# A change to a kernel

A Trainium2 kernel in raw Bass. Each change is traced through the code before it is run; then its result is given, and at the end why.

## The inputs

From the reference program:

~~~python
kernel_name = 'mk_recurrent_d1_jaxref_r8_9edaf7'
_drawn_inputs = setup_inputs
def setup_inputs(seed: int=0):
    np.random.seed(seed)
    _w = jnp.asarray
    def _L0_attn_setup():
        import jax, jax.numpy as jnp
        import numpy as np
        import math
        B, S, D = (1, 256, 512)
        H, KV, HD = (32, 8, 128)
        GROUPS = H // KV
        SYS_LEN, IMG_LEN = (35, 72)
        ENH, SUP = (1.5, 0.5)
        ROPE_BASE = 10000.0
        def _rope_cos_sin(seq_len, dtype):
            inv_freq = 1.0 / ROPE_BASE ** (jnp.arange(0, HD, 2, dtype=jnp.float32) / HD)
            pos = jnp.arange(seq_len, dtype=jnp.float32)
            freqs = pos[:, None] * inv_freq[None, :]
            emb = jnp.concatenate([freqs, freqs], axis=-1)
            return (jnp.cos(emb).astype(dtype), jnp.sin(emb).astype(dtype))
        def _rotate_half(x):
            x1, x2 = (x[..., :HD // 2], x[..., HD // 2:])
            return jnp.concatenate([-x2, x1], axis=-1)
        key = jax.random.key(seed)
        ks = jax.random.split(key, 5)
        scale = 0.02
        return {'hidden_states': jax.random.normal(ks[0], (B, S, D), dtype=jnp.float32), 'wq': jax.random.normal(ks[1], (H * HD, D), dtype=jnp.float32) * scale, 'wk': jax.random.normal(ks[2], (KV * HD, D), dtype=jnp.float32) * scale, 'wv': jax.random.normal(ks[3], (KV * HD, D), dtype=jnp.float32) * scale, 'wo': jax.random.normal(ks[4], (D, H * HD), dtype=jnp.float32) * scale}
    _L0_attn_in = _L0_attn_setup()
    def _L0_ffn_setup():
        import jax, jax.numpy as jnp
        import numpy as np
        LORA_SCALE = 16.0 / jnp.sqrt(16.0)
        TOP_K = 2
        key = jax.random.key(seed)
        k1, k2, k3, k4 = jax.random.split(key, 4)
        B_, S, D, O, E, R = (4, 256, 512, 512, 4, 16)
        x = jax.random.normal(k1, (B_, S, D), dtype=jnp.float32)
        router_w = jax.random.normal(k2, (E, D), dtype=jnp.float32) * 0.02
        A = jax.random.normal(k3, (E, R, D), dtype=jnp.float32) * 0.02
        B = jax.random.normal(k4, (O,), dtype=jnp.float32)
        B = jax.random.normal(k4, (E, O, R), dtype=jnp.float32) * 0.02
        return {'x': x, 'router_w': router_w, 'A': A, 'B': B}
    _L0_ffn_in = _L0_ffn_setup()
    _d = {'L0_attn_hidden_states': _L0_attn_in['hidden_states'], 'L0_attn_wq': _L0_attn_in['wq'], 'L0_attn_wk': _L0_attn_in['wk'], 'L0_attn_wv': _L0_attn_in['wv'], 'L0_attn_wo': _L0_attn_in['wo'], 'L0_ffn_router_w': _L0_ffn_in['router_w'], 'L0_ffn_A': _L0_ffn_in['A'], 'L0_ffn_B': _L0_ffn_in['B']}
    _x0 = _d['L0_attn_hidden_states']
    _d['L0_attn_hidden_states'] = jax.random.normal(jax.random.fold_in(jax.random.key(seed), 1), (8, 256, 512), dtype=_x0.dtype)
    del _x0
    return _d
def setup_inputs(seed=0):
    import zlib
    import numpy as np
    out = dict(_drawn_inputs(seed))
    spreads = {}
    factors = {'L0_attn_wq': 8.0,
     'L0_attn_wk': 8.0,
     'L0_attn_wv': 8.0,
     'L0_attn_wo': 8.0,
     'L0_ffn_router_w': 8.0,
     'L0_ffn_A': 8.0,
     'L0_ffn_B': 8.0}
    for name, (base, spread) in spreads.items():
        noise = np.random.default_rng([zlib.crc32(name.encode()), seed]).standard_normal(out[name].shape)
        drawn = base * np.exp(spread * noise) if base else spread * noise
        out[name] = jnp.asarray(drawn.astype(out[name].dtype))
    for name, factor in factors.items():
        out[name] = (out[name] * factor).astype(out[name].dtype)
    return out
~~~

## The kernel

This version passes the check below. Parts that the changes do not touch are left out, as marked.

~~~python
from contextlib import ExitStack
import numpy as np
import concourse.bass as bass
from concourse import mybir
F32 = mybir.dt.float32
F32R = mybir.dt.float32r
ALU = mybir.AluOpType
ACT = mybir.ActivationFunctionType
AX = mybir.AxisListType
P = 128
BATCHES, SEQ, DM = 8, 256, 512
HEADS, KV_HEADS, HD = 32, 8, 128
GROUP = HEADS // KV_HEADS
EXPERTS, RANK = 4, 16
# ... lines 15 to 18 left out
TOKENS = BATCHES * SEQ
TILES = TOKENS // P
BLOCK = 2 * SEQ
BLOCKS = TOKENS // BLOCK
BLOCK_TILES = BLOCK // P
UNITS = KV_HEADS * BLOCKS
# ... lines 25 to 28 left out
WK, WQ, WV, WO = 0, 1, 5, 6
CHUNKS = 10
AR = EXPERTS * RANK + EXPERTS
ER = EXPERTS * RANK
T_COSQ, T_SINQ, T_COSK, T_SINK, T_MASK, T_RATIO, T_IDENT = 0, 256, 512, 768, 1024, 1280, 1408
# ... lines 34 to 40 stand in the diff
LAST = UNITS - 1
def loop(eng, first, end, body):
    with eng.Fori(first, end) as i:
        body(i)
def build(nc, x, w_seq, a_r, b_t, tables, out):
# ... lines 46 to 49 left out
    with ctx:
# ... lines 51 to 86 left out
        v_hi = sb("v_hi", [P, BLOCK_TILES, HD], F32R)
        v_lo = sb("v_lo", [P, BLOCK_TILES, HD], F32R)
# ... lines 89 to 92 left out
        v_T = sb("v_T", [P, BLOCK])
# ... lines 94 to 107 left out
        ident = tab[:, T_IDENT:T_IDENT + P]
        bank_a = pb("bank_a", [P, 512])
        bank_b = pb("bank_b", [P, 512])
        pair = [pb("pair0", [P, 2, 512]), pb("pair1", [P, 2, 512])]
        pv_ps = pb("pv_ps", [P, 512])
        o_ps = pb("o_ps", [P, 512])
# ... lines 114 to 132 left out
        xlo_done = sem("xlo_done")
# ... lines 134 to 147 left out
        proj_done = [sem(f"proj_done_{k}") for k in KINDS + ["v"]]
        vt_ps = sem("vt_ps")
        rot_done = [sem(f"rot_done_{k}") for k in KINDS]
        sin_done = [sem(f"sin_done_{k}") for k in KINDS]
        cos_done = [sem(f"cos_done_{k}") for k in KINDS]
        sum_done = [sem(f"sum_done_{k}") for k in KINDS]
        qhi_done = [sem(f"qhi_done_{k}") for k in KINDS]
        q_ready = [sem(f"q_ready_{k}") for k in KINDS]
        vT_done = sem("vT_done")
        vhi_done = sem("vhi_done")
        v_ready = sem("v_ready")
# ... lines 159 to 165 left out
        probs_ready = sem("probs_ready")
        pT_ps = sem("pT_ps")
        pThi_done = sem("pThi_done")
        pT_ready = sem("pT_ready")
        pv_done = sem("pv_done")
        attnhi_done = sem("attnhi_done")
        attn_ready = sem("attn_ready")
        o_done = sem("o_done")
        y_added = sem("y_added")
# ... lines 175 to 178 left out
        X_FIRST = 2 * BLOCK_TILES
        SIDE_X = TILES - X_FIRST
        THROUGH = ("x", "ar", "mt", "gt", "d")
        steps = [("x", t) for t in range(X_FIRST, TILES)]
        for b in range(BLOCKS):
            steps += [("ar", b), ("mt", b)]
# ... lines 185 to 201 stand in the diff
            if uses > SIDE_X:
                eng.wait_ge(side_out, uses - SIDE_X)
            elif uses:
                eng.wait_ge(xlo_done, X_FIRST + uses)
        silu_at = {i: before + 1 - SIDE_X for what, i, before in side_plan.values() if what == "d"}
        last_d = max(at for at, (what, _, _) in side_plan.items() if what == "d")
# ... lines 208 to 210 left out
        def is_unit(u, n):
            return isinstance(u, int) and u == n
        def value(eng, v):
            return v if isinstance(v, int) else eng.snap(v)
# ... lines 215 to 221 stand in the diff
                sp.dma_start(x_sb[:, t, :], x_t[t, :, :]).then_inc(x0_in[t], 16)
            for c in range(len(landing)):
                sp.dma_start(landing[c], w_seq[c, :, :]).then_inc(land_in[c], 16)
# ... lines 225 to 231 left out
            def load_chunk(g, c):
                before = (c - 2) % CHUNKS
# ... lines 234 to 269 left out
        def _(pool):
# ... lines 271 to 274 left out
            def inverse_std(b, t=None):
                s = slice(BLOCK_TILES * b, BLOCK_TILES * (b + 1)) if t is None else slice(t, t + 1)
                n = BLOCK_TILES if t is None else 1
                pool.wait_ge(vareps_done, BLOCK_TILES + b if t is None else t + 1)
                nc.gpsimd.tensor_tensor(rstd[:, s], meanvar[:, s, 1], minus_half[:, 0:n], ALU.pow).then_inc(rstd_done, 1)
# ... lines 280 to 287 left out
            def first_low(c):
                pool.wait_ge(whi_done, c + 1)
                nc.gpsimd.tensor_tensor(w_lo[:, c, :], landing[c], w_hi[:, c, :].bitcast(F32), ALU.subtract)\
                    .then_inc(w_ready[c], 1)
# ... lines 292 to 297 left out
            def add_residual(t, s):
                y = y_sum[:, t, :]
                pool.wait_ge(y_gated, t + 1)
                nc.gpsimd.tensor_tensor(y, y, xg[s][0], ALU.add).then_inc(y_final, 1)
            for t in range(BLOCK_TILES):
                inverse_std(0, t)
            for c in range(WQ + 2):
                first_low(c)
            inverse_std(1)
# ... lines 307 to 377 stand in the diff
                    mm = nc.tensor.matmul(dst, w(a, c), xs[:, c, bass.ds(x0, BLOCK)], start=(c == 0 and n == 0),
                                          stop=(c == DC - 1 and n == 2))
            return mm
        def turn_x(t, bank):
            nc.tensor.wait_ge(norm_done, t + 1)
            for c in range(DC):
                mm = nc.tensor.transpose(bank[:, c * P:(c + 1) * P], x_sb[:, t, c * P:(c + 1) * P], ident)
            mm.then_inc(xpose_done, 1)
        def pe_side(u, j, p):
            side = side_at(u, j, p)
            if side is None:
                return
            pe = nc.tensor
# ... lines 391 to 397 stand in the diff
            t0 = BLOCK_TILES * i
            if what == "x":
                if before == 0:
                    pe.wait_ge(xlo_done, X_FIRST)
# ... lines 402 to 412 left out
            elif what == "gt":
# ... lines 414 to 416 left out
                for t in range(BLOCK_TILES):
                    mm = nc.tensor.transpose(o_ps[0:ER, t * P:(t + 1) * P], mid[:, t0 + t, 0:ER], ident)
# ... lines 419 to 423 left out
        def project(kind, bank, chunk, x0, weights):
            nc.tensor.wait_ge(w_ready[chunk], weights)
            three_pass(bank[:, :], lambda w, c: (w_hi, w_lo)[w][:, chunk, c * P:(c + 1) * P], x0)\
# ... lines 427 to 433 stand in the diff
            k0, k1 = slice(SEQ * b, SEQ * b + P), slice(SEQ * b, SEQ * b + SEQ)
            late = slice(SEQ * b + P, SEQ * b + SEQ)
            for h in range(2):
# ... lines 437 to 440 left out
                for n, (a, k) in enumerate(((q_hi, k_hi), (q_hi, k_lo), (q_lo, k_hi))):
                    mm = nc.tensor.matmul(ps[:, h, 2 * P:], a[:, head, late], k[:, k1], start=(n == 0), stop=(n == 2))
            mm.then_inc(scores_done, 1)
        def turn_probs(j):
            ps = pair[j % 2]
            for h in range(2):
                for s in range(ROWS // P):
                    mm = nc.tensor.transpose(ps[:, h, s * P:(s + 1) * P], probs[:, j % 2, h, s * P:(s + 1) * P], ident)
            mm.then_inc(pT_ps, 1)
        def prob_value(j):
# ... lines 451 to 454 left out
            for i, (dst, v, kb, p, c) in enumerate(parts):
                mm = nc.tensor.matmul(dst, v[:, 2 * b + kb, :], p[:, :, c:c + (P if kb else SEQ)], start=(i == 0), stop=(i == 5))
            mm.then_inc(pv_done, 1)
        def output_heads(b, t, bank, heads, weights=None):
            rows = slice(SEQ * b + P * t, SEQ * b + P * (t + 1))
            for h in heads:
                if weights is not None:
                    nc.tensor.wait_ge(w_ready[WO + h], weights)
                for i, (a, w) in enumerate(((attn_hi, w_hi), (attn_hi, w_lo), (attn_lo, w_hi))):
# ... lines 464 to 532 stand in the diff
            def keep_clock(columns, times):
                for _ in range(times):
                    nc.tensor.matmul(o_ps[:, 0:columns], ident, tab[:, 0:columns], start=True, stop=True)
# ... lines 536 to 539 left out
            keep_clock(512, 1)
            pe.wait_ge(xlo_done, BLOCK_TILES)
            project(K, bank_a, WK, 0, 1)
# ... lines 543 to 568 stand in the diff
            pe_unit(LAST)
            n = 4 * UNITS
            for t in range(2):
                output_heads(1, t, (bank_a, bank_b)[t], range(0, 2))
            pe.wait_ge(attn_ready, n)
            for t in range(2):
                output_heads(1, t, (bank_a, bank_b)[t], range(2, GROUP)).then_inc(o_done, 1)
# ... lines 576 to 579 left out
        def store_silu(t):
            nc.scalar.wait_ge(side_out, silu_at[t])
            nc.scalar.dma_start(g_dram[t, :, :], silu[:, t % 2, :]).then_inc(gate_out[t % 2], 16)
        def act_side(u, j, p):
# ... lines 584 to 617 left out
        def q_high(kind, count, used):
            act = nc.scalar
            act.wait_ge(sum_done[kind], count)
            if used is not None:
                act.wait_ge(scores_done, used)
            nc.scalar.activation(q_hi[:, kind - H0, :], cosx[:, BUF[kind], :], ACT.Copy).then_inc(qhi_done[kind], 1)
        def k_high(count, used):
            act = nc.scalar
            act.wait_ge(sum_done[K], count)
            if used is not None:
                act.wait_ge(scores_done, used)
            nc.scalar.activation(k_hi, k_full[:, :], ACT.Copy).then_inc(qhi_done[K], 1)
        def copy_vT(count, before_count):
            act = nc.scalar
# ... lines 632 to 644 stand in the diff
            nc.scalar.activation(probs[:, j % 2, :, 0:P], pair[j % 2][:, :, P:2 * P], ACT.Copy).then_inc(hilo_done, 1)
        def exponents(j, done):
            act = nc.scalar
            act.wait_ge(masked_done, done)
# ... lines 649 to 655 left out
        def normalise_rows(j, done):
# ... lines 657 to 664 left out
        def rows_high(j, done, before):
            act = nc.scalar
            act.wait_ge(pT_ps, done)
            if before is not None:
                act.wait_ge(pv_done, before)
            nc.scalar.activation(pT_hi[:, :, :], pair[j % 2][:, :, 0:ROWS], ACT.Copy).then_inc(pThi_done, 1)
        def attn_high(j, done, old):
            act = nc.scalar
            act.wait_ge(pv_done, done)
            if old is not None:
                act.wait_ge(o_done, old)
# ... lines 676 to 723 stand in the diff
            nc.scalar.dma_start(bT, b_t).then_inc(bT_in, 16)
            def first_high(c):
                nc.scalar.wait_ge(land_in[c], 16)
                nc.scalar.activation(w_hi[:, c, :], landing[c], ACT.Copy).then_inc(whi_done, 1)
            for t in range(BLOCK_TILES - 1):
                x_high(t, first_banks[t])
            first_high(WK)
            x_high(BLOCK_TILES - 1, first_banks[BLOCK_TILES - 1])
# ... lines 732 to 760 stand in the diff
            act_unit(LAST)
        def statistics(tiles, count):
            dve = nc.vector
            for t in tiles:
                ins = nc.vector.bn_stats(stats[:, t % BLOCK_TILES, :], x_sb[:, t, :])
            ins.then_inc(stat_done, 1)
            dve.wait_ge(stat_done, count)
# ... lines 768 to 778 left out
        def block_statistics(b):
            nc.vector.wait_ge(x_in[b], 16)
            statistics(range(BLOCK_TILES * b, BLOCK_TILES * (b + 1)), BLOCK_TILES + b)
        def block_normalise(b):
            normalise(range(BLOCK_TILES * b, BLOCK_TILES * (b + 1)), BLOCK_TILES + b)
# ... lines 784 to 845 left out
        def route_weigh():
# ... lines 847 to 853 left out
            for e in range(EXPERTS):
                m = mid[:, :, RANK * e:RANK * (e + 1)]
                ins = tt(m, m, gate[:, :, e].unsqueeze(2).to_broadcast([P, TILES, RANK]), ALU.mult)
            ins.then_inc(gm_done, 1)
        def cos_product(kind, bank, count, old=None, old_count=None):
# ... lines 859 to 865 stand in the diff
                                    ALU.mult).then_inc(cos_done[kind], 1)
        def rotate(kind, count):
            nc.vector.wait_ge(sin_done[kind], count)
            nc.vector.wait_ge(cos_done[kind], count)
            dst = k_full[:, :] if kind == K else cosx[:, BUF[kind], :]
            nc.vector.tensor_tensor(dst, cosx[:, BUF[kind], :], rot[:, BUF[kind], :], ALU.add)\
                .then_inc(sum_done[kind], 1)
        def q_low(kind, count):
            nc.vector.wait_ge(qhi_done[kind], count)
            h = kind - H0
            nc.vector.tensor_tensor(q_lo[:, h, :], cosx[:, BUF[kind], :], q_hi[:, h, :].bitcast(F32), ALU.subtract)\
                .then_inc(q_ready[kind], 1)
        def k_low(count):
            nc.vector.wait_ge(qhi_done[K], count)
# ... lines 880 to 886 stand in the diff
            s = (slice(None), slice(2 * (j % 2), 2 * (j % 2) + 2), slice(SEQ * (j // 2), SEQ * (j // 2 + 1)))
            nc.vector.tensor_tensor(attn_lo[s], pv_ps[:, :].rearrange("p (h q) -> p h q", h=2),
                                    attn_hi[s].bitcast(F32), ALU.subtract).then_inc(attn_ready, 1)
        def rows_low(j, done):
            nc.vector.wait_ge(pThi_done, done)
            nc.vector.tensor_tensor(pT_lo[:, :, :], pair[j % 2][:, :, 0:ROWS], pT_hi[:, :, :].bitcast(F32),
                                    ALU.subtract).then_inc(pT_ready, 1)
        def mask_rows(j, done):
# ... lines 895 to 914 left out
        def row_inverse(done):
            nc.vector.wait_ge(exp_done, done)
            nc.vector.reciprocal(row_inv[:, :], row_sum[:, :]).then_inc(inv_done, 1)
        def add_tile(tile, done, start=False, final=None, bank=o_ps, xg_set=None, tail=False):
# ... lines 919 to 927 left out
            dve.wait_ge(y_added, done)
            dve.wait_ge(xg_in[xg_set], value(dve, 32 * (final // 2 + 1)) if xg_set < 2 else 32)
            nc.vector.tensor_tensor(y, y, xg[xg_set][1], ALU.mult).then_inc(y_gated, 1)
            if tail:
# ... lines 932 to 995 stand in the diff
                dve.wait_ge(x0_in[t], 16)
                statistics([t], t + 1)
# ... lines 998 to 1004 left out
            cos_product(K, bank_a, 1)
            block_normalise(1)
            cos_product(H0, bank_b, 1)
# ... lines 1008 to 1036 stand in the diff
                add_tile(t, n - 1 + i, final=t, bank=(bank_a, bank_b)[i], xg_set=2 * i, tail=True)
def kernel(**inputs):
    import concourse.bacc as bacc
# ... lines 1040 to 1047 left out
    ar = np.concatenate([np.asarray(inputs["L0_ffn_A"]).reshape(EXPERTS * RANK, DM),
# ... lines 1049 to 1070 left out
~~~

## The check

Each version is built for the chip and then run in the instruction-level simulator with its race detector on. The run must end, and the outputs must be finite and agree with the reference within bounds. A version can fail by a data race, a semaphore race, a deadlock, NaN or inf, wrong values, a read of memory that it has not written, or a refusal by the build. The simulator fills memory that was never written with NaN and refuses most reads of bytes that still belong to an earlier tile.

## Change 1, to the kernel above

~~~diff
--- before.py
+++ after.py
@@ -34,7 +34,7 @@
 T_COLS = 1536
 K, H0, H1, H2, H3 = range(5)
 KINDS = ["k", "h0", "h1", "h2", "h3"]
-BUF = {K: 0, H0: 1, H1: 0, H2: 1, H3: 0}
+BUF = {K: 0, H0: 1, H1: 1, H2: 0, H3: 1}
 V = 5
 WRITTEN = 7
 FINAL = UNITS - BLOCKS
@@ -185,17 +185,17 @@
         steps += [("route", 0), ("exp", 0), ("route", 1)]
         for b in range(BLOCKS):
             steps += [("gt", b)] + [("d", BLOCK_TILES * b + t) for t in range(BLOCK_TILES)]
-        places = [(0, 1, 3), (0, 2, 0), (0, 2, 3), (0, 3, 0), (0, 3, 3), (1, 0, 0), (1, 0, 3), (1, 1, 0)]
-        places += [(1, 2, 3), (1, 3, 0), (1, 3, 3), (2, 0, 0), (2, 0, 3), (2, 1, 0), (2, 1, 3), (2, 2, 0)]
-        places += [(2, 2, 1), (2, 2, 2), (2, 2, 3)]
-        later = [(u, j, p) for u in range(2, WRITTEN) for j in range(4) for p in (0, 3)]
-        places += [at for at in later if at >= (2, 3, 0)][:20]
+        free = [(u, j, p) for u in range(WRITTEN) for j in (1, 2) for p in range(4)]
+        places = [at for at in free if at <= (0, 2, 1)] + [at for at in free if (1, 1, 0) <= at]
+        places = places[:6] + [at for at in places[6:] if at[2] != 3][:len(steps) - 6]
         assert len(places) == len(steps)
         side_plan, through_ps = {}, 0
         for place, (what, i) in zip(places, steps):
             side_plan[place] = (what, i, through_ps)
             through_ps += what in THROUGH
-        assert all(at < (3, 2, 0) for at, (what, _, _) in side_plan.items() if what in ("x", "ar", "mt", "route", "exp"))
+        assert all(at < (3, 3, 0) for at, (what, _, _) in side_plan.items() if what in ("x", "ar", "mt", "route", "exp"))
+        assert all(at < (0, 2, 2) for at, (what, i, _) in side_plan.items() if what == "x" and i < X_FIRST + BLOCK_TILES)
+        assert all(at < (1, 2, 2) for at, (what, _, _) in side_plan.items() if what == "x")
         def side_uses(u, j, p):
             return sum(1 for at, (what, _, _) in side_plan.items() if at < (u, j, p) and what in THROUGH)
         def wait_side(eng, uses):
@@ -215,7 +215,7 @@
         def slots(eng, u):
             return {c: value(eng, 4 * u + c) for c in range(-2, 8)}
         def units(eng, u):
-            return [value(eng, u + c) if c else u for c in range(3)]
+            return [value(eng, u + c) if c else u for c in range(4)]
         @block.sync
         def _(sp):
             for t in range(BLOCK_TILES):
@@ -307,71 +307,69 @@
             first_low(WQ + 2)
             pool.wait_ge(tables_in, 16)
             sin_product(K, 1)
+            first_low(WV)
+            sin_product(H0, 1)
             first_low(WQ + 3)
-            sin_product(H0, 1)
-            first_low(WV)
             sin_product(H1, 1)
             sin_product(H2, 1)
+            inverse_std(2)
             sin_product(H3, 1)
+            sin_product(K, 2)
+            inverse_std(3)
+            sin_product(H0, 2)
             def group(g, g_next):
                 first = is_unit(g, 0)
                 u0 = value(pool, 4 * g)
+                old = None if g_next is None else value(pool, u0 + 4)
                 for i in range(BLOCKS):
-                    last = g_next is None and i == BLOCKS - 1
-                    ahead = None if last else value(pool, u0 + i + 2)
-                    used = None if last else value(pool, u0 + i + 2)
-                    for j in range(4):
-                        if g_next is None and 4 * i + j > 2:
-                            add_residual(4 * i + j - 3, (4 * i + j - 3) % 2)
-                        if j == 0 and not last:
-                            sin_product(K, ahead)
-                        if j == 0 and i == 0 and first:
-                            inverse_std(2)
-                        if j == 1:
-                            if i == 0 and not first:
-                                pool.wait_ge(o_done, value(pool, 4 * u0))
-                                split(g, WO)
-                            if not last:
-                                sin_product(H0, ahead)
-                            if i == 0 and not first:
-                                split(g, WO + 1)
-                            if not last:
-                                sin_product(H1, ahead)
-                            if i == 0 and first:
-                                inverse_std(3)
-                                split(g, WO)
-                                split(g, WO + 1)
-                        if j == 2:
-                            if i == 0:
-                                split(g, WO + 2)
-                            if not last:
-                                sin_product(H2, ahead)
-                            if i == 0:
-                                split(g, WO + 3)
-                            if not last:
-                                sin_product(H3, ahead)
-                        if g_next is None:
-                            continue
-                        if (i, j) == (2, 1):
-                            pool.wait_ge(proj_done[K], used)
-                            split(g_next, WK)
-                            pool.wait_ge(proj_done[H0], used)
-                            split(g_next, WQ)
-                        elif (i, j) == (2, 2):
-                            pool.wait_ge(proj_done[H1], used)
-                            split(g_next, WQ + 1)
-                        elif (i, j) == (2, 3):
-                            pool.wait_ge(proj_done[H2], used)
-                            split(g_next, WQ + 2)
-                            pool.wait_ge(proj_done[H3], used)
-                            split(g_next, WQ + 3)
-                        elif (i, j) == (3, 0):
-                            pool.wait_ge(proj_done[V], value(pool, u0 + i + 1))
-                            split(g_next, WV)
+                    c2 = None if g_next is None and i == 3 else value(pool, u0 + i + 2)
+                    c3 = None if g_next is None and i >= 2 else value(pool, u0 + i + 3)
+                    if g_next is not None and i == 2:
+                        split(g_next, WQ)
+                    if g_next is None and i > 0:
+                        add_residual(4 * i - 2, 0)
+                        add_residual(4 * i - 1, 1)
+                    if i == 0:
+                        if not first:
+                            pool.wait_ge(o_done, value(pool, 4 * u0))
+                        split(g, WO)
+                        split(g, WO + 1)
+                    if c2 is not None:
+                        sin_product(H1, c2)
+                    if i == 0:
+                        split(g, WO + 2)
+                    if c2 is not None:
+                        sin_product(H2, c2)
+                    if i == 0:
+                        split(g, WO + 3)
+                    if c2 is not None:
+                        sin_product(H3, c2)
+                    if g_next is not None and i == 2:
+                        pool.wait_ge(proj_done[H1], old)
+                        split(g_next, WQ + 1)
+                    if c3 is not None:
+                        sin_product(K, c3)
+                    if c3 is not None:
+                        sin_product(H0, c3)
+                    if g_next is not None and i == 1:
+                        pool.wait_ge(proj_done[K], old)
+                        split(g_next, WK)
+                        pool.wait_ge(proj_done[H0], old)
+                    if g_next is not None and i == 2:
+                        pool.wait_ge(proj_done[H2], old)
+                        split(g_next, WQ + 2)
+                        pool.wait_ge(proj_done[H3], old)
+                        split(g_next, WQ + 3)
+                        pool.wait_ge(proj_done[V], old)
+                        split(g_next, WV)
+                    if g_next is None:
+                        add_residual(4 * i, 0)
+                        if i < 3:
+                            add_residual(4 * i + 1, 1)
             group(0, 1)
             loop(pool, 1, KV_HEADS - 1, lambda g: group(g, pool.snap(g + 1)))
             group(KV_HEADS - 1, None)
-            add_residual(TILES - 3, (TILES - 3) % 2)
+            add_residual(TILES - 3, 1)
         def three_pass(dst, w, x0):
             for c in range(DC):
                 for n, (a, xs) in enumerate(((0, xT_hi), (0, xT_lo), (1, xT_hi))):
@@ -391,7 +389,7 @@
             what, i, before = side
             if what not in THROUGH:
                 return
-            tiles = max(0, 4 * u + j - 2 + (p == 3))
+            tiles = 4 * u
             if tiles:
                 pe.wait_ge(y_added, tiles)
             wait_side(pe, before)
@@ -427,7 +425,7 @@
                 .then_inc(proj_done[kind], 1)
         def turn_v():
             for t in range(BLOCK_TILES):
-                mm = nc.tensor.transpose(bank_b[:, t * P:(t + 1) * P], v_T[:, t * P:(t + 1) * P], ident)
+                mm = nc.tensor.transpose(bank_a[:, t * P:(t + 1) * P], v_T[:, t * P:(t + 1) * P], ident)
             mm.then_inc(vt_ps, 1)
         def scores(j):
             b, hp, ps = j // 2, j % 2, pair[j % 2]
@@ -464,69 +462,99 @@
                     mm = nc.tensor.matmul(bank[:, :], a[:, h, rows], w[:, WO + h, :], start=(h == 0 and i == 0),
                                           stop=(h == GROUP - 1 and i == 2))
             return mm
+        def bank_free(kind, count):
+            nc.tensor.wait_ge(rot_done[kind], count)
+            nc.tensor.wait_ge(cos_done[kind], count)
+        def next_scores(j, done, kinds, count):
+            nc.tensor.wait_ge(pT_ready, done)
+            for kind in kinds:
+                nc.tensor.wait_ge(q_ready[kind], count)
+            scores(j)
+        def output_tile(b, t, attn, before, weights=None, uses=0):
+            pe = nc.tensor
+            if uses:
+                wait_side(pe, uses)
+            pe.wait_ge(attn_ready, attn)
+            if before is not None:
+                pe.wait_ge(y_added, before)
+            output_heads(b, t, o_ps, range(GROUP), weights=weights).then_inc(o_done, 1)
         def pe_unit(u):
             pe = nc.tensor
-            last = is_unit(u, LAST)
-            c0, c1, c2 = units(pe, u)
+            first, last, ahead = is_unit(u, 0), is_unit(u, LAST), not (is_unit(u, LAST) or is_unit(u, LAST - 1))
+            c0, c1, c2, c3 = units(pe, u)
             n4 = slots(pe, u)
-            x_next = value(pe, ((u + 1) % BLOCKS) * BLOCK)
-            w_own = value(pe, u // BLOCKS + 1)
-            w_next = value(pe, (u + 1) // BLOCKS + 1)
-            for j in range(4):
-                n = n4[j]
-                pe.wait_ge(probs_ready, n4[j + 1])
-                turn_probs(j)
-                pe_side(u, j, 0)
-                if not last:
-                    if j == 0:
-                        if isinstance(u, int) and u < BLOCKS - 1:
-                            pe.wait_ge(xlo_done, BLOCK_TILES * (u + 2))
-                        pe.wait_ge(cos_done[H3], c1)
-                        project(K, bank_a, WK, x_next, w_next)
-                    elif j == 1:
-                        pe.wait_ge(cos_done[K], c2)
-                        project(H1, bank_a, WQ + 1, x_next, w_next)
-                    elif j == 2:
-                        pe.wait_ge(cos_done[H1], c2)
-                        project(H3, bank_a, WQ + 3, x_next, w_next)
-                    else:
-                        pe.wait_ge(cos_done[H2], c2)
-                        project(V, bank_b, WV, x_next, w_next)
-                pe_side(u, j, 1)
-                pe.wait_ge(pT_ready, n4[j + 1])
-                if j < 2 or not last:
-                    if j == 2:
-                        for kind in (K, H0, H1):
-                            pe.wait_ge(q_ready[kind], c2)
-                    elif j == 3:
-                        for kind in (H2, H3):
-                            pe.wait_ge(q_ready[kind], c2)
-                    scores((j + 2) % 4)
-                if j == 0:
-                    pe.wait_ge(v_ready, c1)
-                if not (is_unit(u, 0) and j == 0):
-                    pe.wait_ge(attn_ready, n)
-                prob_value(j)
-                pe_side(u, j, 2)
-                if not (is_unit(u, 0) and j < 2):
-                    if isinstance(u, int) and u < WRITTEN:
-                        wait_side(pe, side_uses(u, j, 3))
-                    b, t = ((j - 2) % 4) // 2, j % 2
-                    pe.wait_ge(attn_ready, n4[j - t])
-                    if not (is_unit(u, 0) and j == 2):
-                        pe.wait_ge(y_added, n4[j - 2])
-                    output_heads(b, t, o_ps, range(GROUP), weights=w_own if j == 2 else None).then_inc(o_done, 1)
-                if not last:
-                    if j == 0:
-                        pe.wait_ge(v_ready, c1)
-                        project(H0, bank_b, WQ, x_next, w_next)
-                    elif j == 1:
-                        pe.wait_ge(cos_done[H0], c2)
-                        project(H2, bank_b, WQ + 2, x_next, w_next)
-                    elif j == 3:
-                        pe.wait_ge(vT_done, c2)
-                        turn_v()
-                pe_side(u, j, 3)
+            x_1 = value(pe, ((u + 1) % BLOCKS) * BLOCK)
+            x_2 = value(pe, ((u + 2) % BLOCKS) * BLOCK)
+            w_0 = value(pe, u // BLOCKS + 1)
+            w_1 = value(pe, (u + 1) // BLOCKS + 1)
+            w_2 = value(pe, (u + 2) // BLOCKS + 1)
+            uses = (lambda j: side_uses(u, j, 0)) if isinstance(u, int) and u < WRITTEN else (lambda j: 0)
+            pe.wait_ge(probs_ready, n4[1])
+            turn_probs(0)
+            if not first:
+                output_tile(1, 0, n4[0], n4[-2], uses=uses(0))
+            next_scores(2, n4[1], (), None)
+            pe.wait_ge(v_ready, c1)
+            if not first:
+                pe.wait_ge(attn_ready, n4[0])
+            prob_value(0)
+            if not first:
+                output_tile(1, 1, n4[0], n4[-1])
+            pe.wait_ge(probs_ready, n4[2])
+            turn_probs(1)
+            if not last:
+                bank_free(K, c2)
+                project(H1, bank_a, WQ + 1, x_1, w_1)
+            pe_side(u, 1, 0)
+            next_scores(3, n4[2], (), None)
+            pe.wait_ge(attn_ready, n4[1])
+            prob_value(1)
+            pe_side(u, 1, 1)
+            if not last:
+                bank_free(H0, c2)
+                project(H2, bank_b, WQ + 2, x_1, w_1)
+            pe_side(u, 1, 2)
+            if not last:
+                bank_free(H1, c2)
+                project(V, bank_a, WV, x_1, w_1)
+            pe_side(u, 1, 3)
+            pe.wait_ge(probs_ready, n4[3])
+            turn_probs(2)
+            if not last:
+                bank_free(H2, c2)
+                project(H3, bank_b, WQ + 3, x_1, w_1)
+            pe_side(u, 2, 0)
+            if not last:
+                next_scores(0, n4[3], (K, H0, H1), c2)
+            pe.wait_ge(pT_ready, n4[3])
+            pe.wait_ge(attn_ready, n4[2])
+            prob_value(2)
+            pe_side(u, 2, 1)
+            if ahead:
+                if isinstance(u, int) and u < BLOCKS - 2:
+                    pe.wait_ge(xlo_done, BLOCK_TILES * (u + 3))
+                pe.wait_ge(vT_done, c2)
+                project(K, bank_a, WK, x_2, w_2)
+            pe_side(u, 2, 2)
+            if ahead:
+                bank_free(H3, c2)
+                project(H0, bank_b, WQ, x_2, w_2)
+            pe_side(u, 2, 3)
+            pe.wait_ge(probs_ready, n4[4])
+            turn_probs(3)
+            output_tile(0, 0, n4[2], None if first else n4[0], weights=w_0, uses=uses(3))
+            if not last:
+                next_scores(1, n4[4], (H2, H3), c2)
+            pe.wait_ge(pT_ready, n4[4])
+            pe.wait_ge(attn_ready, n4[3])
+            prob_value(3)
+            if not last:
+                if ahead:
+                    bank_free(K, c3)
+                else:
+                    pe.wait_ge(vT_done, c2)
+                turn_v()
+            output_tile(0, 1, n4[2], n4[1])
         @block.tensor
         def _(pe):
             pe.wait_ge(tables_in, 16)
@@ -543,26 +571,29 @@
             project(H0, bank_b, WQ, 0, 1)
             project(H1, pv_ps, WQ + 1, 0, 1)
             project(H2, o_ps, WQ + 2, 0, 1)
-            pe.wait_ge(cos_done[K], 1)
-            project(H3, bank_a, WQ + 3, 0, 1)
+            bank_free(K, 1)
+            project(V, bank_a, WV, 0, 1)
             turn_x(4, first_banks[4])
             turn_x(5, first_banks[5])
-            pe.wait_ge(cos_done[H0], 1)
-            project(V, bank_b, WV, 0, 1)
+            bank_free(H0, 1)
+            project(H3, bank_b, WQ + 3, 0, 1)
             for kind in (K, H0, H1):
                 pe.wait_ge(q_ready[kind], 1)
             scores(0)
-            pe.wait_ge(cos_done[H1], 1)
+            bank_free(H1, 1)
             turn_x(6, first_banks[6])
-            pe.wait_ge(cos_done[H2], 1)
+            bank_free(H2, 1)
             turn_x(7, first_banks[7])
             pe.wait_ge(vT_done, 1)
             turn_v()
+            pe.wait_ge(xlo_done, X_FIRST)
+            bank_free(H3, 1)
+            project(H0, bank_b, WQ, BLOCK, 1)
             for kind in (H2, H3):
                 pe.wait_ge(q_ready[kind], 1)
-            pe.wait_ge(xlo_done, 6)
             scores(1)
-            pe.wait_ge(xlo_done, X_FIRST)
+            pe.wait_ge(v_ready, 1)
+            project(K, bank_a, WK, BLOCK, 1)
             for u in range(WRITTEN):
                 pe_unit(u)
             loop(pe, WRITTEN, LAST, pe_unit)
@@ -632,13 +663,13 @@
             act.wait_ge(proj_done[V], count)
             if before_count is not None:
                 act.wait_ge(vt_ps, before_count)
-            nc.scalar.activation(v_T[:, :], bank_b[:, :], ACT.Copy).then_inc(vT_done, 1)
+            nc.scalar.activation(v_T[:, :], bank_a[:, :], ACT.Copy).then_inc(vT_done, 1)
         def v_high(count, used):
             act = nc.scalar
             act.wait_ge(vt_ps, count)
             if used is not None:
                 act.wait_ge(pv_done, used)
-            nc.scalar.activation(v_hi[:, :, :], bank_b[:, :].rearrange("p (k d) -> p k d", k=BLOCK_TILES),
+            nc.scalar.activation(v_hi[:, :, :], bank_a[:, :].rearrange("p (k d) -> p k d", k=BLOCK_TILES),
                                  ACT.Copy).then_inc(vhi_done, 1)
         def low_scores(j, done):
             nc.scalar.wait_ge(scores_done, done)
@@ -676,48 +707,65 @@
             nc.scalar.activation(attn_hi[:, 2 * (j % 2):2 * (j % 2) + 2, SEQ * (j // 2):SEQ * (j // 2 + 1)],
                                  pv_ps[:, :].rearrange("p (h q) -> p h q", h=2), ACT.Copy).then_inc(attnhi_done, 1)
         def act_unit(u):
-            first, last = is_unit(u, 0), is_unit(u, LAST)
-            c0, c1, c2 = units(nc.scalar, u)
+            first, last, ahead = is_unit(u, 0), is_unit(u, LAST), not (is_unit(u, LAST) or is_unit(u, LAST - 1))
+            c0, c1, c2, c3 = units(nc.scalar, u)
             n4 = slots(nc.scalar, u)
-            for j in range(4):
-                n = n4[j]
-                end = last and j == 3
-                if j == 0:
-                    v_high(c1, None if first else n4[0])
-                rows_high(j, n4[j + 1], None if first and j == 0 else n)
-                act_side(u, j, 0)
-                if j == 1 and not last:
-                    swap_halves(H0, bank_b, c2, H2, c1)
-                elif j == 2 and not last:
-                    swap_halves(H2, bank_b, c2, H0, c2)
-                    q_high(H1, c2, n4[3])
-                elif j == 3 and not last:
-                    q_high(H3, c2, n4[4])
-                if not end:
-                    exponents((j + 1) % 4, n4[j + 2])
-                if j == 0 and not last:
-                    swap_halves(K, bank_a, c2, H3, c1)
-                elif j == 1 and not last:
-                    swap_halves(H1, bank_a, c2, K, c2)
-                elif j == 2 and not last:
-                    swap_halves(H3, bank_a, c2, H1, c2)
-                elif j == 3 and not last:
-                    copy_vT(c2, c1)
-                act_side(u, j, 1)
-                if j < 2 or not last:
-                    low_scores((j + 2) % 4, n4[j + 3])
-                if j == 1 and not last:
-                    k_high(c2, n4[4])
-                    q_high(H0, c2, n4[3])
-                elif j == 2 and not last:
-                    q_high(H2, c2, n4[4])
-                if not end:
-                    normalise_rows((j + 1) % 4, n4[j + 2])
-                attn_high(j, n4[j + 1], None if first and j < 3 else n4[(-2, -2, 0, 0)[j]])
-                act_side(u, j, 2)
-                act_side(u, j, 3)
-                if is_unit(u, last_d[0]) and j == last_d[1]:
-                    store_silu(TILES - 1)
+            rows_high(0, n4[1], None if first else n4[0])
+            normalise_rows(1, n4[2])
+            low_scores(2, n4[3])
+            if not last:
+                q_high(H0, c2, n4[3])
+            attn_high(0, n4[1], None if first else n4[-2])
+            exponents(2, n4[3])
+            rows_high(1, n4[2], n4[1])
+            normalise_rows(2, n4[3])
+            if not last:
+                swap_halves(H1, bank_a, c2, H0, c2)
+            act_side(u, 1, 0)
+            low_scores(3, n4[4])
+            if not last:
+                k_high(c2, n4[4])
+            attn_high(1, n4[2], None if first else n4[-2])
+            act_side(u, 1, 1)
+            if not last:
+                q_high(H1, c2, n4[3])
+            exponents(3, n4[4])
+            if not last:
+                swap_halves(H2, bank_b, c2, K, c2)
+            act_side(u, 1, 2)
+            normalise_rows(3, n4[4])
+            if not last:
+                copy_vT(c2, c1)
+            act_side(u, 1, 3)
+            rows_high(2, n4[3], n4[2])
+            if not last:
+                q_high(H2, c2, n4[4])
+                swap_halves(H3, bank_b, c2, H1, c2)
+            act_side(u, 2, 0)
+            if not last:
+                low_scores(0, n4[5])
+            attn_high(2, n4[3], None if first else n4[0])
+            act_side(u, 2, 1)
+            if not last:
+                exponents(0, n4[5])
+                q_high(H3, c2, n4[4])
+            if ahead:
+                swap_halves(K, bank_a, c3, H2, c2)
+            act_side(u, 2, 2)
+            if not last:
+                normalise_rows(0, n4[5])
+            if ahead:
+                swap_halves(H0, bank_b, c3, H3, c2)
+            act_side(u, 2, 3)
+            rows_high(3, n4[4], n4[3])
+            if not last:
+                low_scores(1, n4[6])
+            attn_high(3, n4[4], None if first else n4[0])
+            if not last:
+                v_high(c2, n4[4])
+                exponents(1, n4[6])
+            if is_unit(u, last_d[0]):
+                store_silu(TILES - 1)
         @block.scalar
         def _(act):
             nc.scalar.dma_start(tab[:, :], tables).then_inc(tables_in, 16)
@@ -732,29 +780,33 @@
             for c in range(WQ, WQ + 3):
                 first_high(c)
             swap_halves(K, bank_a, 1, None, None)
+            first_high(WV)
+            swap_halves(H0, bank_b, 1, None, None)
             first_high(WQ + 3)
-            swap_halves(H0, bank_b, 1, None, None)
-            first_high(WV)
             k_high(1, None)
-            swap_halves(H1, pv_ps, 1, K, 1)
+            swap_halves(H1, pv_ps, 1, H0, 1)
             q_high(H0, 1, None)
-            swap_halves(H2, o_ps, 1, H0, 1)
+            swap_halves(H2, o_ps, 1, K, 1)
             q_high(H1, 1, None)
-            swap_halves(H3, bank_a, 1, H1, 1)
+            copy_vT(1, None)
             x_high(4, first_banks[4])
             x_high(5, first_banks[5])
+            swap_halves(H3, bank_b, 1, H1, 1)
             act.wait_ge(w_ready[WQ + 2], 1)
             act.wait_ge(w_ready[WQ + 3], 1)
             act.wait_ge(w_ready[WV], 1)
             low_scores(0, 1)
             q_high(H2, 1, None)
-            copy_vT(1, None)
             x_high(6, first_banks[6])
             x_high(7, first_banks[7])
+            v_high(1, None)
             q_high(H3, 1, None)
             exponents(0, 1)
+            swap_halves(H0, bank_b, 2, H3, 1)
             low_scores(1, 2)
             normalise_rows(0, 1)
+            swap_halves(K, bank_a, 2, H2, 1)
+            exponents(1, 2)
             for u in range(WRITTEN):
                 act_unit(u)
             loop(act, WRITTEN, LAST, act_unit)
@@ -859,7 +911,7 @@
             s = T_COSK if kind == K else T_COSQ
             if old is not None:
                 nc.vector.wait_ge(q_ready[old], old_count)
-            nc.vector.wait_ge(rot_done[kind], count)
+            nc.vector.wait_ge(proj_done[kind], count)
             nc.vector.tensor_tensor(cosx[:, BUF[kind], :].rearrange("p (b t) -> p b t", b=2),
                                     bank[:, :].rearrange("p (b t) -> p b t", b=2),
                                     tab[:, s:s + SEQ].unsqueeze(1).to_broadcast([P, 2, SEQ]),
@@ -880,7 +932,7 @@
             nc.vector.tensor_tensor(k_lo, k_full[:, :], k_hi.bitcast(F32), ALU.subtract).then_inc(q_ready[K], 1)
         def v_low(count):
             nc.vector.wait_ge(vhi_done, count)
-            nc.vector.tensor_tensor(v_lo[:, :, :], bank_b[:, :].rearrange("p (k d) -> p k d", k=BLOCK_TILES),
+            nc.vector.tensor_tensor(v_lo[:, :, :], bank_a[:, :].rearrange("p (k d) -> p k d", k=BLOCK_TILES),
                                     v_hi[:, :, :].bitcast(F32), ALU.subtract).then_inc(v_ready, 1)
         def attn_low(j, done):
             nc.vector.wait_ge(attnhi_done, done)
@@ -932,64 +984,84 @@
                 dve.wait_ge(y_gated, final + 1)
                 dve.wait_ge(y_final, final)
                 nc.vector.tensor_tensor(y, y, xg[xg_set][0], ALU.add).then_inc(y_final, 1)
-        def dve_unit(u, final_from=4):
-            first, last = is_unit(u, 0), is_unit(u, LAST)
-            c0, c1, c2 = units(nc.vector, u)
+        def dve_unit(u):
+            first, last, ahead = is_unit(u, 0), is_unit(u, LAST), not (is_unit(u, LAST) or is_unit(u, LAST - 1))
+            c0, c1, c2, c3 = units(nc.vector, u)
             n4 = slots(nc.vector, u)
-            for j in range(4):
-                n = n4[j]
-                end = last and j == 3
-                if j == 0:
-                    v_low(c1)
-                rows_low(j, n4[j + 1])
-                dve_side(u, j, 0)
-                if j == 1 and not last:
-                    cos_product(H0, bank_b, c2, H2, c1)
-                elif j == 2 and not last:
-                    cos_product(H2, bank_b, c2, H0, c2)
-                    q_low(H1, c2)
-                elif j == 3 and not last:
-                    q_low(H3, c2)
-                if not end:
-                    row_inverse(n4[j + 2])
-                if j == 0 and not last:
-                    cos_product(K, bank_a, c2, H3, c1)
-                elif j == 1 and not last:
-                    rotate(H0, c2)
-                    cos_product(H1, bank_a, c2)
-                elif j == 2 and not last:
-                    rotate(H2, c2)
-                    cos_product(H3, bank_a, c2, H1, c2)
-                if first and j == 0:
-                    block_statistics(2)
-                elif first and j == 1:
-                    block_normalise(2)
-                    block_statistics(3)
-                elif first and j == 2:
-                    block_normalise(3)
-                if is_unit(u, 1) and j == 2:
-                    split_ar()
-                dve_side(u, j, 1)
-                if j < 2 or not last:
-                    mask_rows((j + 2) % 4, n4[j + 3])
-                if j == 0 and not last:
-                    rotate(K, c2)
-                elif j == 1 and not last:
-                    k_low(c2)
-                    q_low(H0, c2)
-                    rotate(H1, c2)
-                elif j == 2 and not last:
-                    q_low(H2, c2)
-                    rotate(H3, c2)
-                attn_low(j, n4[j + 1])
-                dve_side(u, j, 2)
-                if not (first and j < 2):
-                    final = None
-                    if j >= final_from:
-                        final = value(nc.vector, n4[j - 2] - 4 * FINAL)
-                    add_tile(value(nc.vector, (4 * u + j + TILES - 2) % TILES), n4[j - 1],
-                             start=isinstance(u, int) and 4 * u + j - 2 < TILES, final=final, xg_set=j % 2)
-                dve_side(u, j, 3)
+            closing = isinstance(u, int) and u >= FINAL
+            def tile_in(b, t):
+                k = 2 * b + t
+                back = 4 if b else 0
+                final = 4 * (u - FINAL) + k - back if closing and not (u == FINAL and b) else None
+                add_tile(value(nc.vector, (4 * u + k - back + TILES) % TILES), value(nc.vector, 4 * u + k + 1 - back),
+                         start=isinstance(u, int) and u - b < BLOCKS, final=final, xg_set=t)
+            rows_low(0, n4[1])
+            if not first:
+                tile_in(1, 0)
+            mask_rows(2, n4[3])
+            if not last:
+                q_low(H0, c2)
+            attn_low(0, n4[1])
+            if not first:
+                tile_in(1, 1)
+            if first:
+                block_normalise(2)
+                block_statistics(3)
+            row_inverse(n4[3])
+            rows_low(1, n4[2])
+            if not last:
+                cos_product(H1, bank_a, c2, H0, c2)
+            dve_side(u, 1, 0)
+            mask_rows(3, n4[4])
+            if not last:
+                rotate(H1, c2)
+                k_low(c2)
+            attn_low(1, n4[2])
+            dve_side(u, 1, 1)
+            if first:
+                block_normalise(3)
+            if not last:
+                q_low(H1, c2)
+                cos_product(H2, bank_b, c2)
+            dve_side(u, 1, 2)
+            row_inverse(n4[4])
+            if not last:
+                rotate(H2, c2)
+            dve_side(u, 1, 3)
+            rows_low(2, n4[3])
+            if is_unit(u, 1):
+                split_ar()
+            if not last:
+                q_low(H2, c2)
+                cos_product(H3, bank_b, c2, H1, c2)
+            dve_side(u, 2, 0)
+            if not last:
+                mask_rows(0, n4[5])
+                rotate(H3, c2)
+            attn_low(2, n4[3])
+            dve_side(u, 2, 1)
+            if not last:
+                row_inverse(n4[5])
+                q_low(H3, c2)
+            if ahead:
+                cos_product(K, bank_a, c3, H2, c2)
+            dve_side(u, 2, 2)
+            if ahead:
+                rotate(K, c3)
+                cos_product(H0, bank_b, c3, H3, c2)
+            dve_side(u, 2, 3)
+            rows_low(3, n4[4])
+            tile_in(0, 0)
+            if ahead:
+                rotate(H0, c3)
+            if not last:
+                mask_rows(1, n4[6])
+            attn_low(3, n4[4])
+            if not last:
+                v_low(c2)
+            tile_in(0, 1)
+            if not last:
+                row_inverse(n4[6])
         @block.vector
         def _(dve):
             for t in range(BLOCK_TILES):
@@ -1008,29 +1080,35 @@
             rotate(K, 1)
             k_low(1)
             rotate(H0, 1)
-            cos_product(H1, pv_ps, 1)
             q_low(H0, 1)
+            cos_product(H1, pv_ps, 1, H0, 1)
+            cos_product(H2, o_ps, 1)
             rotate(H1, 1)
-            cos_product(H2, o_ps, 1, H0, 1)
             q_low(H1, 1)
             rotate(H2, 1)
-            cos_product(H3, bank_a, 1, H1, 1)
             x_low(4, first_banks[4])
             x_low(5, first_banks[5])
+            cos_product(H3, bank_b, 1, H1, 1)
             mask_rows(0, 1)
             q_low(H2, 1)
-            rotate(H3, 1)
             x_low(6, first_banks[6])
             x_low(7, first_banks[7])
+            rotate(H3, 1)
+            v_low(1)
             q_low(H3, 1)
             row_inverse(1)
+            cos_product(H0, bank_b, 2, H3, 1)
             mask_rows(1, 2)
+            rotate(H0, 2)
+            block_statistics(2)
+            cos_product(K, bank_a, 2, H2, 1)
+            rotate(K, 2)
+            row_inverse(2)
             for u in range(WRITTEN):
                 dve_unit(u)
             loop(dve, WRITTEN, FINAL, dve_unit)
-            dve_unit(FINAL, final_from=2)
-            loop(dve, FINAL + 1, LAST, lambda u: dve_unit(u, final_from=0))
-            dve_unit(LAST, final_from=0)
+            for u in range(FINAL, UNITS):
+                dve_unit(u)
             n = 4 * UNITS
             for i in range(2):
                 t = TILES - 2 + i
~~~

### Trace

1. The diff, hunk by hunk.
   - `BUF`: K and H2 share `cosx`/`rot` slot 0. H0, H1 and H3 share slot 1.
   - `places`: a new side plan on j in (1, 2), plus new asserts.
   - `units` returns c0..c3.
   - Pool: new `sin_product` and `split` order, with c2/c3 counts.
   - `pe_side`: the `y_added` count becomes 4*u.
   - `turn_v`, `copy_vT`, `v_high` and `v_low` move from bank_b to bank_a.
   - `pe_unit`, `act_unit` and `dve_unit` are unrolled. K and H0 are projected two units ahead under a flag `ahead`.
   - Prologues on PE, ACT and DVE are reordered.
   - `cos_product` waits on `proj_done` in place of `rot_done`.
   - The DVE tail becomes `for u in range(FINAL, UNITS): dve_unit(u)`.

2. Side plan counts. `steps` holds 8 x, 8 ar/mt, 3 route/exp, 4 gt and 16 d, which is 39. `free` up to (0,2,1) gives 6 places. Units 1 to 6 give 48 places, or 36 without p == 3, and 33 are taken. The first four x steps end at (0,1,3), before (0,2,2). The last x is at (1,1,1), before (1,2,2). Step 19 (the second route) falls on (3,1,0), before (3,3,0). All four asserts hold.

3. Are `cosx` and `rot` reused safely? Slot 1 runs H0, H1, H3, H0. The calls name H0 as old for H1, H1 for H3, and H3 at the previous count for H0, on both `cos_product` and `swap_halves`. Slot 0 runs K, H2, K. H2's `cos_product` names no old kind, but `k_low(c2)` stands before it on DVE and waits `qhi_done[K]`, which comes after K's `rotate`. K's `cos_product` at c3 waits `q_ready[H2]` at c2. The `cosx` side is ordered by these lines; the body of `swap_halves` is left out.

4. bank_a within unit u runs H1, V, K, `turn_v`. V waits `bank_free(H1, c2)`. K waits `vT_done` c2. `turn_v` waits `bank_free(K, c3)`. The next unit's H1 follows the `v_ready` wait. bank_b runs H2, H3, H0, and each waits on its predecessor's `bank_free`. Both banks are guarded against PE overwriting.

5. Do ACT and DVE now read one bank at once? `cos_product` no longer waits `rot_done`, so `swap_halves(H1, bank_a, ...)` and `cos_product(H1, bank_a, ...)` are ordered only behind the projection. The Trainium skill's PSUM page says even a ScalarE read with a VectorE read on one bank and quadrant collides on the chip. Both are reads, and no byte changes. Whether this race detector reports two reads is not settled by the printed lines, so the point stays open as a possible earlier failure.

6. q and k overwrites. Prologue scores make counts 1 and 2. Unit u issues scores 2, 3, 0, 1, reaching 4u+3 to 4u+6. `q_high(H0, c2, n4[3])` waits 4u+3, the last use of heads 0 and 1. `k_high(c2, n4[4])` waits 4u+4, after `scores(3)`. `v_high(c2, n4[4])` waits for `prob_value(3)`. Each overwrite waits for its last reader.

7. Softmax order. ACT runs exponents(1), normalise(1), exponents(2), normalise(2) and so on, alternating as before. Each `mask_rows` on DVE follows the `row_inverse` of the preceding pair, which waits for its exponents. The alternation that the single `row_sum` and `row_inv` need is kept.

8. Weight replacement, group g, old = 4g+4. At i == 1 Pool waits `proj_done[K]` and `proj_done[H0]` at 4g+4, which PE reaches in unit 4g+1 through c3, then splits WK. PE in unit 4g+2 needs w_2 = (4g+4)//4+1 = g+2. The waits line up for a middle group.

9. Does every engine take the same `ahead` decision in each unit? `ahead = not (is_unit(u, LAST) or is_unit(u, LAST - 1))`, and `is_unit` is `isinstance(u, int) and u == n`. UNITS = 8*4 = 32, so LAST = 31, LAST - 1 = 30 and FINAL = 28.

10. On PE, `loop(pe, WRITTEN, LAST, pe_unit)` covers units 7 to 30 with a loop register, followed by `pe_unit(LAST)`. The end is exclusive, since Pool's `loop(pool, 1, KV_HEADS - 1, ...)` is followed by `group(KV_HEADS - 1, None)`. Unit 30 therefore runs inside the register loop, where `is_unit(u, 30)` is False and `ahead` is True. `loop(act, WRITTEN, LAST, act_unit)` has the same shape, so ACT also takes the branch.

11. DVE stops its loop at FINAL and runs units 28 to 31 as Python integers. In unit 30 its `ahead` is False. Pool agrees with DVE: `c3 = None if g_next is None and i >= 2`, so group 7 omits K and H0 at i = 2, which is unit 30. Only PE and ACT attempt the extra projection.

12. Unit 30 on PE: c3 = 33. `project(K, bank_a, WK, x_2, w_2)` has w_2 = 32//4+1 = 9. Pool supplies WK by one `first_low` and by `split(g_next, WK)` for g_next 1 to 7, eight versions. The increment inside `split` is left out, but the working counts g+1 imply one each, so the wait for 9 is not met.

13. The hang does not rest on that unseen increment. If K were projected, PE would next meet `bank_free(H3, c2)` and then `bank_free(K, c3)` before `turn_v`, which waits `cos_done[K]` at 33. DVE increments it in the prologue at 1 and 2, then once in each of units 0 to 29, at 3 to 32. Units 30 and 31 add none, so 32 is the final value and PE stops for ever in unit 30.

14. The dependents follow. ACT in unit 30 waits in `swap_halves(K, bank_a, c3, ...)` for a projection or its successors. The last `turn_v`, v for unit 31 and the last output tiles never come. DVE waits for rows or v, and the stores are never complete.

15. Remaining places. Pool's early `inverse_std(2)` and `inverse_std(3)` precede the DVE normalise calls of unit 0. DVE's `tile_in` counts are 4u+k+1-back, matching PE's order of (1,0), (1,1), (0,0), (0,1). No further stall appears.

16. Weighing. The mismatch of `ahead` between the register loops on PE/ACT and the integer units on DVE stops the run on every schedule at unit 30. The unordered pair of bank reads in step 5 would come earlier if reported, but it involves no write. The forecast is a hang, with a bank conflict as the runner-up.

Verdict before the run: it deadlocks (chance of passing: 3 in 100).

### Result

The version failed with a data race.

~~~text
PsumBankConflict: PSUM bank conflict (core 0): DVE READ(bank_a) and the earlier Activation READ(bank_a) both use PSUM bank 0, partitions 0-31, and nothing orders them: the earlier instruction is Activation instruction #12 and engine DVE is only synchronized with Activation instructions through #7.
Prior Instruction I-3389 : ACT Activation out=[dt.float32@rot_set+65536:[[1024, 64], [1, 512]]] in=[dt.float32@bank_a_set:[[512, 64], [1, 512]], 0, 1, 0] func=ActivationFunctionType.Copy  update:S[rot_done_k]++1
Current Instruction I-4611 : DVE TensorTensor wait:S[proj_done_k]>=1 out=[dt.float32@cosx_set:[[1024, 128], [1, 512]]] in=[dt.float32@bank_a_set:[[512, 128], [1, 512]], dt.float32@tab_set+512:[[1536, 128], [0, 2], [1, 256]]] op=AluOpType.mult  update:S[cos_done_k]++1
~~~

## Trying a fix

Step 5 found it: `rot_done_k` and `cos_done_k` come from unordered ACT and DVE reads of `bank_a`; `cos_product` must wait for `rot_done`, which covers every kind. Steps 10 to 13's unit-30 hang, Pool's early `inverse_std` calls and late `split_ar` need mending too.

~~~diff
--- before.py
+++ after.py
@@ -313,9 +313,9 @@
             sin_product(H1, 1)
             sin_product(H2, 1)
-            inverse_std(2)
             sin_product(H3, 1)
             sin_product(K, 2)
+            sin_product(H0, 2)
+            inverse_std(2)
             inverse_std(3)
-            sin_product(H0, 2)
             def group(g, g_next):
                 first = is_unit(g, 0)
@@ -597,5 +597,6 @@
             for u in range(WRITTEN):
                 pe_unit(u)
-            loop(pe, WRITTEN, LAST, pe_unit)
+            loop(pe, WRITTEN, LAST - 1, pe_unit)
+            pe_unit(LAST - 1)
             pe_unit(LAST)
             n = 4 * UNITS
@@ -810,5 +811,6 @@
             for u in range(WRITTEN):
                 act_unit(u)
-            loop(act, WRITTEN, LAST, act_unit)
+            loop(act, WRITTEN, LAST - 1, act_unit)
+            act_unit(LAST - 1)
             act_unit(LAST)
         def statistics(tiles, count):
@@ -912,5 +914,5 @@
             if old is not None:
                 nc.vector.wait_ge(q_ready[old], old_count)
-            nc.vector.wait_ge(proj_done[kind], count)
+            nc.vector.wait_ge(rot_done[kind], count)
             nc.vector.tensor_tensor(cosx[:, BUF[kind], :].rearrange("p (b t) -> p b t", b=2),
                                     bank[:, :].rearrange("p (b t) -> p b t", b=2),
@@ -1019,4 +1021,6 @@
             attn_low(1, n4[2])
             dve_side(u, 1, 1)
+            if is_unit(u, 1):
+                split_ar()
             if first:
                 block_normalise(3)
@@ -1030,6 +1034,4 @@
             dve_side(u, 1, 3)
             rows_low(2, n4[3])
-            if is_unit(u, 1):
-                split_ar()
             if not last:
                 q_low(H2, c2)
~~~

The reads are ordered, and integer unit 30 clears `ahead`. `inverse_std(2)` likely blocked `sin_product(H3, 1)`, which DVE needs before `block_statistics(2)`; `inverse_std(3)` likewise blocked `sin_product(H0, 2)`. The first `ar` step is at (1, 1, 2), while `split_ar` followed `rows_low(2)`, which needs PE's later `turn_probs(2)`. No cycle remains in the printed order. Left-out load waits, side bodies and space totals are the risk, so a pass is somewhat likelier than not. Chance of passing: 62 in 100.

The patched version passed the check.

The pass confirms that the six edits together satisfy the check; the patched version was not run on a chip. Restoring `rot_done` cures the reported conflict and gives up the overlap of the two reads. No run tested the unit-30, `inverse_std` or `split_ar` edits alone, and the last two rest partly on left-out lines, as "likely" admits only for `inverse_std`. The `rot_done` wait in `bank_free` is now implied by `cos_done` and could be dropped.

## Why change 1 failed

The deciding rule is in the Trainium skill's PSUM page: two engines on one bank and quadrant collide, reads against reads included. Before the change, the `rot_done[kind]` wait in `cos_product` kept ACT's `swap_halves` read ahead of DVE's.

That page reports error 1004 and mostly wrong data for colliding readers. A chip would be harmed whenever the two reads overlap, which a shared starting point makes likely.

The trace in hindsight. Step 5 reached the same kind of pair, with H1 in place of K, and the right rule, then left it open: "Whether this race detector reports two reads is not settled by the printed lines". The result counts a PSUM bank conflict as a data race. Step 16 then ranked the pair below the hang because "it involves no write", which the rule does not require. K's first pair stands in the prologue, long before unit 30.

Steps 9 to 13 describe a second fault. Their arithmetic holds: 32 units, `is_unit(u, 30)` false for a register, `cos_done[K]` ending at 32 against a wait for 33. That hang was not run, since the conflict came first. The patched version ends the PE and ACT loops at `LAST - 1` and calls unit 30 with an integer. The recounts in steps 2, 6 and 8 also hold, though step 8 misplaces one wait: Pool calls `split(g_next, WK)` before it waits for `proj_done[H0]`.

Step 15's "No further stall appears" does not fit the printed order. Pool's `inverse_std(2)` waits for `vareps_done` at 6 before `sin_product(H3, 1)`, while DVE's `rotate(H3, 1)` waits for `sin_done[H3]` before `block_statistics(2)`. The lines that raise the two semaphores are left out, but if `statistics` raises the first and `sin_product` the second, as names and counts indicate, Pool and DVE wait for each other in the prologue, and step 16's stop at unit 30 is never reached. The patched version moves both early `inverse_std` calls behind `sin_product(H0, 2)`; no run showed this stall by itself. Step 15 also missed `split_ar()`: if the `ar` step at (1, 1, 2) waits for it, as the name indicates, PE stops there before `turn_probs(2)`, while DVE waits in `rows_low(2)` ahead of `split_ar()`. The lines that would show that wait are left out.

To carry over. When a change replaces a wait on another engine's completion by a wait on the producer both engines share, check whether the old wait also kept two readers off one PSUM bank and quadrant. ScalarE and VectorE reads there need an order even with no write.
